# Reordered ScalarE copies in the attention pipeline, and a four-deep x1 ring with a four-step loop in the feed-forward phase

A Trainium2 kernel in raw Bass, reviewed for correctness before it was run.

## The reference

~~~python
import numpy as np
import jax
import jax.numpy as jnp
def _softmax(x, axis=-1):
    return jax.nn.softmax(x, axis=axis)
def _gelu(x):
    return jax.nn.gelu(x, approximate=True)
def _silu(x):
    return jax.nn.silu(x)
def _sigmoid(x):
    return jax.nn.sigmoid(x)
def _layernorm(x, axis=-1, eps=1e-05):
    m = jnp.mean(x, axis=axis, keepdims=True)
    v = jnp.var(x, axis=axis, keepdims=True)
    return (x - m) / jnp.sqrt(v + eps)
def _scatter_add(tgt, idx, src, axis=0):
    return tgt.at[idx].add(src)
def _segment_sum(src, seg, n):
    return jax.ops.segment_sum(src, seg, n)
kernel_name = 'mk_sandwich_d1_jaxref_r2_46a774'
def setup_inputs(seed: int=0):
    np.random.seed(seed)
    _w = jnp.asarray
    def _L0_attn_setup():
        import jax, jax.numpy as jnp
        import numpy as np
        from jax import lax
        B, T, D, H = (4, 2048, 512, 16)
        d = D // H
        key = jax.random.key(seed)
        k0, k1, k2, k3, k4 = jax.random.split(key, 5)
        s = 1.0 / np.sqrt(D)
        x = jax.random.normal(k0, (B, T, D), dtype=jnp.float32)
        Wv = jax.random.normal(k1, (D, D), dtype=jnp.float32) * s
        Wo = jax.random.normal(k2, (D, D), dtype=jnp.float32) * s
        Wg = jax.random.normal(k3, (H, D), dtype=jnp.float32) * s
        Wb = jax.random.normal(k4, (H, D), dtype=jnp.float32) * s
        return {'x': x, 'Wv': Wv, 'Wo': Wo, 'Wg': Wg, 'Wb': Wb}
    _L0_attn_in = _L0_attn_setup()
    def _L0_ffn_setup():
        import jax, jax.numpy as jnp
        import numpy as np
        LN_EPS = 0.001
        EPS = 1e-05
        QB = 128.0
        def ste_round(x):
            return x + jax.lax.stop_gradient(jnp.round(x) - x)
        key = jax.random.key(seed)
        k1, k2 = jax.random.split(key)
        x = jax.random.normal(k1, (4, 4096, 512), dtype=jnp.float32)
        weight = jax.random.normal(k2, (512, 512), dtype=jnp.float32) * 0.02
        ln_gamma = jnp.ones((512,), dtype=jnp.float32)
        ln_beta = jnp.zeros((512,), dtype=jnp.float32)
        return {'x': x, 'weight': weight, 'ln_gamma': ln_gamma, 'ln_beta': ln_beta}
    _L0_ffn_in = _L0_ffn_setup()
    _d = {'L0_attn_x': _L0_attn_in['x'], 'L0_attn_Wv': _L0_attn_in['Wv'], 'L0_attn_Wo': _L0_attn_in['Wo'], 'L0_attn_Wg': _L0_attn_in['Wg'], 'L0_attn_Wb': _L0_attn_in['Wb'], 'L0_ffn_weight': _L0_ffn_in['weight'], 'L0_ffn_ln_gamma': _L0_ffn_in['ln_gamma'], 'L0_ffn_ln_beta': _L0_ffn_in['ln_beta']}
    _x0 = _d['L0_attn_x']
    _d['L0_attn_x'] = jax.random.normal(jax.random.fold_in(jax.random.key(seed), 1), (4, 4096, 512), dtype=_x0.dtype)
    del _x0
    return _d
def reference(L0_attn_x, L0_attn_Wv, L0_attn_Wo, L0_attn_Wg, L0_attn_Wb, L0_ffn_weight, L0_ffn_ln_gamma, L0_ffn_ln_beta):
    def _L0_attn_ref(x, Wv, Wo, Wg, Wb):
        import jax, jax.numpy as jnp
        import numpy as np
        from jax import lax
        B, T, D, H = (4, 2048, 512, 16)
        d = D // H
        Bb, Tt, Dd = x.shape
        dd = Dd // H
        rk = x.reshape(Bb, Tt, H, dd)
        rk = rk / jnp.maximum(jnp.linalg.norm(rk, axis=-1, keepdims=True), 1e-12)
        wk = jnp.pad(rk[:, :-1], ((0, 0), (1, 0), (0, 0), (0, 0)))
        v = (x @ Wv.T).reshape(Bb, Tt, H, dd)
        gate = jax.nn.sigmoid(x @ Wg.T)
        beta = jax.nn.sigmoid(x @ Wb.T)
        def step(S, inp):
            rk_t, wk_t, v_t, g_t, b_t = inp
            pred = jnp.einsum('bhk,bhkd->bhd', wk_t, S)
            err = (v_t - pred) * b_t[..., None]
            S = S + wk_t[..., None] * err[..., None, :]
            o = jnp.einsum('bhk,bhkd->bhd', rk_t, S) * g_t[..., None]
            return (S, o)
        to_time = lambda a: jnp.moveaxis(a, 1, 0)
        xs = (to_time(rk), to_time(wk), to_time(v), to_time(gate), to_time(beta))
        S0 = jnp.zeros((Bb, H, dd, dd), x.dtype)
        _, out = lax.scan(step, S0, xs)
        out = jnp.moveaxis(out, 0, 1).reshape(Bb, Tt, Dd)
        return out @ Wo.T
    def _L0_ffn_ref(x, weight, ln_gamma, ln_beta):
        import jax, jax.numpy as jnp
        import numpy as np
        LN_EPS = 0.001
        EPS = 1e-05
        QB = 128.0
        def ste_round(x):
            return x + jax.lax.stop_gradient(jnp.round(x) - x)
        mu = jnp.mean(x, axis=-1, keepdims=True)
        var = jnp.var(x, axis=-1, keepdims=True)
        xn = (x - mu) * jax.lax.rsqrt(var + LN_EPS) * ln_gamma + ln_beta
        beta = jnp.mean(jnp.abs(weight))
        w_q = jnp.clip(ste_round(weight / (beta + EPS)), -1.0, 1.0)
        gamma = jnp.max(jnp.abs(xn))
        xq = jnp.clip(xn * QB / gamma, -QB + EPS, QB - EPS)
        y = jnp.einsum('bsd,du->bsu', xq, w_q)
        return y * (gamma * beta / QB)
    x = L0_attn_x
    x = x + _layernorm(_L0_attn_ref(_layernorm(x, axis=-1), L0_attn_Wv, L0_attn_Wo, L0_attn_Wg, L0_attn_Wb), axis=-1)
    x = x + _layernorm(_L0_ffn_ref(_layernorm(x, axis=-1), L0_ffn_weight, L0_ffn_ln_gamma, L0_ffn_ln_beta), axis=-1)
    return x
_drawn_inputs = setup_inputs
def setup_inputs(seed=0):
    import zlib
    import numpy as np
    out = dict(_drawn_inputs(seed))
    spreads = {'L0_ffn_ln_gamma': (1.0, 0.2), 'L0_ffn_ln_beta': (0.0, 0.1)}
    factors = {}
    for name, (base, spread) in spreads.items():
        noise = np.random.default_rng([zlib.crc32(name.encode()), seed]).standard_normal(out[name].shape)
        drawn = base * np.exp(spread * noise) if base else spread * noise
        out[name] = jnp.asarray(drawn.astype(out[name].dtype))
    for name, factor in factors.items():
        out[name] = (out[name] * factor).astype(out[name].dtype)
    return out
~~~

## The kernel before

This version deadlocked:

~~~text
DeadlockException: Deadlock detected!
simulate(): machine quiescent with 9 timeline(s) still parked — deadlock:
  core 0 I-2776: parked on SemWait { wait: SyncWait { sync_type: semaphore, id: 157, ant_name: Some("gate_psum"), wait_mode: sem_ge_imm, wait_value: Some(5), wait_reg: None }, receive_overhead_ns: 8 }
  core 0 I-2778: parked on DeviceAcquire { device: Engine { engine: Activation, component: WAIT_STAGE }, role: OTHER, parts: DeviceParts { mask: 65535, mode: 0 } }
  core 0 I-2780: parked on DeviceAcquire { device: Engine { engine: Activation, component: WAIT_STAGE }, role: OTHER, parts: DeviceParts { mask: 65535, mode: 0 } }
  core 0 I-2783: parked on DeviceAcquire { device: Engine { engine: Activation, component: WAIT_STAGE }, role: OTHER, parts: DeviceParts { mask: 65535, mode: 0 } }
  core 0 I-285: parked on SemWait { wait: SyncWait { sync_type: semaphore, id: 139, ant_name: Some("xhat_done"), wait_mode: sem_ge_imm, wait_value: Some(10), wait_reg: None }, receive_overhead_ns: 0 }
  core 0 I-4488: parked on SemWait { wait: SyncWait { sync_type: semaphore, id: 170, ant_name: Some("pred_psum"), wait_mode: sem_ge_imm, wait_value: Some(2), wait_reg: None }, receive_overhead_ns: 11 }
  core 0 I-773: parked on SemWait { wait: SyncWait { sync_type: semaphore, id: 173, ant_name: Some("err_done"), wait_mode: sem_ge_imm, wait_value: Some(1), wait_reg: None }, receive_overhead_ns: 35 }
[cut]
~~~

Parts that the change does not touch are left out, as marked.

~~~python
from contextlib import ExitStack
import concourse.bass as bass
from concourse import mybir
ALU = mybir.AluOpType
ACT = mybir.ActivationFunctionType
AX_X = mybir.AxisListType.X
F32 = mybir.dt.float32
F16 = mybir.dt.float16
I32 = mybir.dt.int32
RMAX = bass.bass_isa.ReduceOp.max
RADD = bass.bass_isa.ReduceOp.add
P = 128
B, T, D, H = 4, 4096, 512, 16
HD = D // H
C = P // B
KB = D // P
NT = T // C
BODY = 8
HALF = C // 2
LN_EPS = 1e-5
FFN_LN_EPS = 1e-3
QB, Q_EPS = 128.0, 1e-5
NORM2_MIN = 1e-24
LN_SHIFT = 40
G = 4
NG = NT // G
PARTS3 = ((0, 0), (0, 1), (1, 0))
def setup(nc, io, k):
    with ExitStack() as ctx:
        def sb(name, shape, dt=F32):
            return ctx.enter_context(nc.sbuf_tensor(name, shape, dt))
        def sem(name):
            return ctx.enter_context(nc.semaphore(name))
# ... lines 34 to 48 left out
        banks = [ctx.enter_context(nc.psum_tensor(f"sbank{i}", [P, D], F32)) for i in range(2)]
# ... lines 50 to 181 left out
LAG_LOAD = 10
LAG_STATS = 9
LAG_XHAT = 8
LAG_TURN = 7
LAG_NORM = 6
LAG_V = 5
LAG_GRAM = 4
LAG_OUT = -1
LAG_RES = -2
LAG_STATS2 = -3
LAG_Z = -4
LAG_XN = -5
LAG_MAX = -6
FIRST, LAST = -LAG_LOAD, NT - 1 - LAG_MAX
def attention(nc, io, k):
    with ExitStack() as ctx:
        def sb(name, shape, dt=F32):
            return ctx.enter_context(nc.sbuf_tensor(name, shape, dt))
        def bank(name):
            return ctx.enter_context(nc.psum_tensor(name, [P, D], F32))
        def sem(name):
            return ctx.enter_context(nc.semaphore(name))
# ... lines 204 to 297 left out
        def _(sp):
# ... lines 299 to 315 left out
            for i in range(4):
                sp.wait_ge(x1_stored[i], 16 * NT // 4)
        @block.gpsimd
        def _(pool):
            pool.memset(state[:, 0, :], 0.0).then_inc(s["state_done"], 1)
            pool.memset(gates[:, BODY - 1, :], 0.0).then_inc(s["first_gate"], 1)
            def step(base, j):
                n, l, live = on(base, j, LAG_XHAT)
                if live:
# ... lines 325 to 327 left out
                    mv, sc = ln_mv[:, l % 2, :], ln_sc[:, l % 2, :]
                    pool.tensor_tensor(sc[:, 2:3], mv[:, 1:2], k["ln_eps"][:, :], ALU.add).then_inc(s["ln_veps"], 1)
                    pool.tensor_tensor(sc[:, 3:4], mv[:, 0:1], k["minus_one"][:, :], ALU.mult).then_inc(s["ln_veps"], 1)
                    wait(pool, s["ln_veps"], n * 2 + 2)
                    pool.tensor_tensor(sc[:, 0:1], sc[:, 2:3], k["neg_half"][:, :], ALU.pow).then_inc(s["ln_rstd"], 1)
                    wait(pool, s["ln_rstd"], n + 1)
                    pool.tensor_tensor(sc[:, 1:2], sc[:, 3:4], sc[:, 0:1], ALU.mult).then_inc(s["ln_scale"], 1)
                n, l, live = on(base, j, LAG_RES)
                if live:
                    wait(pool, s["y_stats"], n + 1)
                    wait(pool, s["yn_done"], n - 1)
                    mv, sc = y_mv[:, l % 2, :], y_sc[:, l % 2, :]
                    pool.tensor_tensor(sc[:, 2:3], mv[:, 1:2], k["attn_eps"][:, :], ALU.add).then_inc(s["y_veps"], 1)
                    pool.tensor_tensor(sc[:, 3:4], mv[:, 0:1], k["minus_one"][:, :], ALU.mult).then_inc(s["y_veps"], 1)
                    wait(pool, s["y_veps"], n * 2 + 2)
                    pool.tensor_tensor(sc[:, 0:1], sc[:, 2:3], k["neg_half"][:, :], ALU.pow).then_inc(s["y_rstd"], 1)
                    wait(pool, s["y_rstd"], n + 1)
                    pool.tensor_tensor(sc[:, 1:2], sc[:, 3:4], sc[:, 0:1], ALU.mult).then_inc(s["y_scale"], 1)
                n, l, live = on(base, j, LAG_Z)
                if live:
                    wait(pool, s["z_stats"], n + 1)
                    wait(pool, s["z_done"], n - 1)
                    mv, sc = z_mv[:, l % 2, :], z_sc[:, l % 2, :]
                    pool.tensor_tensor(sc[:, 2:3], mv[:, 1:2], k["z_gain"][:, :], ALU.mult).then_inc(s["z_gain"], 1)
                    pool.tensor_tensor(sc[:, 3:4], mv[:, 0:1], k["minus_one"][:, :], ALU.mult).then_inc(s["z_veps"], 1)
                    wait(pool, s["z_gain"], n + 1)
                    pool.tensor_tensor(sc[:, 4:5], sc[:, 2:3], k["z_eps"][:, :], ALU.add).then_inc(s["z_veps"], 1)
                    wait(pool, s["z_veps"], n * 2 + 2)
                    pool.tensor_tensor(sc[:, 0:1], sc[:, 4:5], k["neg_half"][:, :], ALU.pow).then_inc(s["z_rstd"], 1)
                    wait(pool, s["z_rstd"], n + 1)
                    pool.tensor_tensor(sc[:, 1:2], sc[:, 3:4], sc[:, 0:1], ALU.mult).then_inc(s["z_scale"], 1)
                    wait(pool, s["z_scale"], n + 1)
                    pool.tensor_copy(k["z_scale"][:, bass.ds(n * 2, 2)], sc[:, 0:2]).then_inc(s["z_kept"], 1)
                n, l, live = on(base, j, LAG_GRAM)
                if live:
# ... lines 363 to 366 left out
                    pool.tensor_tensor(b_mask[:, l % 2, :, :], spread(beta),
                                       k["neg_mask"][:, :].unsqueeze(1).to_broadcast([P, H, C]), ALU.mult).then_inc(s["bmask_done"], 1)
                    pool.tensor_tensor(heads(key_b[:, l, :]), heads(key[:, l % 2, :]), spread(beta),
                                       ALU.mult).then_inc(s["keyb_done"], 1)
# ... lines 371 to 378 left out
                if live:
                    wait(pool, s["err_done"], n + 1)
                    wait(pool, s["o_done"], n)
                    pool.tensor_tensor(pred[:, :], val[:, l, :], err[:, l % 2, :], ALU.subtract).then_inc(s["pred_done"], 1)
                    wait(pool, s["pred_done"], n + 1)
                    wait(pool, s["ot_psum"], n - 1)
                    wait(pool, s["gate_done"], n + 1)
                    pool.tensor_tensor(heads(o_g[:, l % 2, :]), heads(pred[:, :]), spread(gate[:, l, :]),
                                       ALU.mult).then_inc(s["o_done"], 1)
                n, l, live = on(base, j, LAG_XN)
                if live:
# ... lines 390 to 393 left out
                    wait(pool, s["max_done"], n - 1)
                    pool.tensor_tensor(xn[:, l % 2, :], xn_g[:, :], k["beta_bc"][:, :], ALU.add).then_inc(s["xn_done"], 1)
                n, l, live = on(base, j, LAG_RES)
                if live:
# ... lines 398 to 402 left out
                    wait(pool, s["z_done"], n - 3)
                    pool.tensor_tensor(x1[:, l % 4, :], y_n[:, l % 2, :], x_res[:, l % 4, :], ALU.add).then_inc(s["x1_done"], 1)
            run(pool, step)
        @block.scalar
        def _(act):
            def step(base, j):
                n, l, live = on(base, j, LAG_XHAT)
                if live:
# ... lines 411 to 415 left out
                    nc.scalar.activation(x_hat[:, l % 4, :], x_in[:, l % 4, :], ACT.Identity,
                                         scale=sc[:, 0:1], bias=sc[:, 1:2]).then_inc(s["xhat_done"], 1)
                    wait(act, s["ss_sum"], n - 1)
                    nc.scalar.activation(x_sq[:, l % 2, :], x_in[:, l % 4, :], ACT.Square,
                                         scale=sc[:, 0:1], bias=sc[:, 1:2]).then_inc(s["sq_done"], 1)
                n, l, live = on(base, j, LAG_TURN)
                if live:
# ... lines 423 to 425 left out
                    nc.scalar.activation(last, src[:, :, :, 0:1], ACT.Copy)
                    nc.scalar.activation(most, src[:, :, :, 1:C], ACT.Copy).then_inc(s["xt_hi"], 1)
                n, l, live = on(base, j, LAG_NORM)
                if live:
                    wait(act, s["ss_done"], n + 1)
                    wait(act, s["rn0_done"], n)
                    nc.scalar.activation(ss_ln[:, :], ss[:, l % 2, :], ACT.Ln, scale=float(2 ** LN_SHIFT)).then_inc(s["ln_done"], 1)
                    wait(act, s["ln_done"], n + 1)
                    wait(act, s["rn_done"], n - 1)
                    nc.scalar.activation(rn0[:, l % 2, :], ss_ln[:, :], ACT.Exp, scale=-0.5,
                                         bias=k["rn_bias"][:, 0:1]).then_inc(s["rn0_done"], 1)
                n, l, live = on(base, j, LAG_RES)
                if live:
                    wait(act, s["y_scale"], n + 1)
                    wait(act, s["x1_done"], n - 1)
                    sc = y_sc[:, l % 2, :]
                    nc.scalar.activation(y_n[:, l % 2, :], ps_y[:, :], ACT.Identity,
                                         scale=sc[:, 0:1], bias=sc[:, 1:2]).then_inc(s["yn_done"], 1)
                n, l, live = on(base, j, LAG_V)
                if live:
                    wait(act, s["g_psum"], n + 1)
                    wait(act, s["gden_done"], n - 1)
                    nc.scalar.activation(g_exp[:, l % 2, :], ps_g[:, 0:2 * H], ACT.Exp,
                                         scale=k["gate_unit"][:, 0:1]).then_inc(s["gexp_done"], 1)
                    wait(act, s["v_psum"], n + 1)
                    wait(act, s["o_done"], n - 7)
                    wait(act, s["rhs_done"], n - 7)
                    nc.scalar.activation(val[:, l, :], ps_v[:, :], ACT.Copy).then_inc(s["v_done"], 1)
                n, l, live = on(base, j, LAG_GRAM)
                if live:
                    wait(act, s["gate_psum"], n + 1)
                    wait(act, s["o_done"], n - 7)
                    nc.scalar.activation(gate[:, l, :], ps_g[:, 2 * H:3 * H], ACT.Copy).then_inc(s["gate_done"], 1)
                n, l, live = on(base, j, 0)
                if live:
                    wait(act, s["err_psum"], n + 1)
                    wait(act, s["o_done"], n - 1)
                    wait(act, s["s_psum"], n - 1)
                    nc.scalar.activation(err[:, l % 2, :], ps_chain[:, :], ACT.Copy).then_inc(s["err_done"], 1)
                n, l, live = on(base, j, LAG_OUT)
                if live:
                    wait(act, s["ot_psum"], n + 1)
                    wait(act, s["y_psum"], n - 1)
                    nc.scalar.activation(ot[:, l % 2, 0, :, :].rearrange("p k t -> p (k t)"), ps_ot[:, :],
                                         ACT.Copy).then_inc(s["ot_hi"], 1)
                n, l, live = on(base, j, LAG_Z)
                if live:
                    wait(act, s["z_scale"], n + 1)
                    wait(act, s["xng_done"], n - 1)
                    wait(act, s["x1_done"], n + 1)
                    sc = z_sc[:, l % 2, :]
                    nc.scalar.activation(z[:, l % 2, :], x1[:, l % 4, :], ACT.Identity,
                                         scale=sc[:, 0:1], bias=sc[:, 1:2]).then_inc(s["z_done"], 1)
                n, l, live = on(base, j, 0)
                if live:
                    wait(act, s["s_psum"], n + 1)
                    wait(act, s["pred_psum"], n)
                    nc.scalar.activation(state[:, (l + 1) % 2, :], ps_s[:, :], ACT.Copy).then_inc(s["state_done"], 1)
            nc.scalar.preload_act_table_set("natural_log_exp_and_others")
            run(act, step)
        @block.vector
        def _(dve):
# ... lines 488 to 490 left out
            def solve(base, j, part):
# ... lines 492 to 505 left out
                for c in range(cut[part], cut[part + 1]):
# ... lines 507 to 510 left out
                    dve.tensor_tensor(tmp, sys[:, c + 1:C, c:c + 1].to_broadcast(shape),
                                      sys[:, c:c + 1, 0:c].to_broadcast(shape), ALU.mult).then_inc(s["elim_prod"], 1)
                    dve.wait_ge(s["elim_prod"], q * (C - 2) + c)
                    dve.tensor_tensor(dst, dst, tmp, ALU.add).then_inc(s["elim_done"], 1)
                if not first and part == 2:
                    dve.wait_ge(s["elim_done"], q * (C - 2) + (C - 2))
                    wait(dve, s["err_psum"], q * 2 - 2)
                    dve.transpose(t_t[:, ring, :, :, :].rearrange("p a h i -> p i (a h)"), sys[:, :, :]).then_inc(s["tt_done"], 1)
            def step(base, j):
                n, l, live = on(base, j, 0)
                if live:
                    wait(dve, s["pred_psum"], n + 1)
                    wait(dve, s["v_done"], n + 1)
                    wait(dve, s["err_psum"], n - 1)
                    dve.tensor_tensor(rhs[:, l % 2, :], val[:, l, :], ps_chain[:, :], ALU.subtract).then_inc(s["rhs_done"], 1)
                n, l, live = on(base, j, LAG_RES)
                if live:
# ... lines 528 to 539 left out
                if live:
                    dve.bn_aggr(y_mv[:, l % 2, :], y_raw[:, :]).then_inc(s["y_stats"], 1)
                n, l, live = on(base, j, LAG_TURN)
                if live:
# ... lines 544 to 546 left out
                    dve.tensor_tensor(last, src[:, :, :, 0:1], last_hi, ALU.subtract)
                    dve.tensor_tensor(most, src[:, :, :, 1:C], most_hi, ALU.subtract).then_inc(s["xt_lo"], 1)
                solve(base, j, 0)
                n, l, live = on(base, j, LAG_NORM)
                if live:
# ... lines 552 to 561 left out
                    dve.scalar_tensor_tensor(out=rn[:, l % 2, :], in0=t[:, 1, :], scalar=1.5, in1=y,
                                             op0=ALU.add, op1=ALU.mult).then_inc(s["rn_done"], 1)
                n, l, live = on(base, j, LAG_TURN)
                if live:
                    wait(dve, s["sq_done"], n + 1)
                    wait(dve, s["ss_done"], n)
                    dve.tensor_reduce(ss_raw[:, :], heads(x_sq[:, l % 2, :]), AX_X, ALU.add).then_inc(s["ss_sum"], 1)
                    wait(dve, s["ss_sum"], n + 1)
                    wait(dve, s["ln_done"], n - 1)
                    wait(dve, s["rn_half"], n - 1)
                    dve.tensor_scalar(ss[:, l % 2, :], ss_raw[:, :], NORM2_MIN, None, ALU.max).then_inc(s["ss_done"], 1)
                n, l, live = on(base, j, LAG_OUT)
                if live:
                    wait(dve, s["ot_hi"], n + 1)
                    wait(dve, s["y_psum"], n - 1)
                    dve.tensor_tensor(ot[:, l % 2, 1, :, :].rearrange("p k t -> p (k t)"), ps_ot[:, :],
                                      ot[:, l % 2, 0, :, :].rearrange("p k t -> p (k t)"), ALU.subtract).then_inc(s["ot_lo"], 1)
                solve(base, j, 1)
                n, l, live = on(base, j, LAG_V)
                if live:
                    wait(dve, s["gexp_done"], n + 1)
                    wait(dve, s["gates_done"], n)
                    dve.tensor_scalar(g_den[:, :], g_exp[:, l % 2, :], 1.0, None, ALU.add).then_inc(s["gden_done"], 1)
                    wait(dve, s["gden_done"], n + 1)
                    wait(dve, s["gate_psum"], n - 6)
                    wait(dve, s["keyb_done"], n - 7)
                    dve.reciprocal(gates[:, l, :], g_den[:, :]).then_inc(s["gates_done"], 1)
                n, l, live = on(base, j, LAG_GRAM)
                if live:
                    wait(dve, s["gram_psum"], n + 1)
                    wait(dve, s["bmask_done"], n + 1)
                    wait(dve, s["sys_done"], times(base, BODY // 2, (j + LAG_GRAM) // 2))
                    flat = m_t[:, l % 2, :, :].rearrange("p h i -> p (h i)")
                    dve.tensor_tensor(flat, ps_gram[:, :], b_mask[:, l % 2, :, :].rearrange("p h i -> p (h i)"),
# ... lines 596 to 619 left out
                if live:
                    dve.bn_aggr(z_mv[:, l % 2, :], z_raw[:, :]).then_inc(s["z_stats"], 1)
                n, l, live = on(base, j, LAG_STATS)
                if live:
                    dve.bn_aggr(ln_mv[:, l % 2, :], ln_raw[:, :]).then_inc(s["ln_stats"], 1)
            run(dve, step)
        @block.tensor
        def _(pe):
# ... lines 628 to 651 left out
            def step(base, j):
                n, l, live = on(base, j, 0)
                if live:
                    if not on(base, j - 1, LAG_OUT)[2]:
                        chain_ready(base, j)
                    for h, q, e in blocks():
                        last = pe.matmul(ps_chain[q, e], key_t[q, l, h, :], state[q, l % 2, e], start=True, stop=True)
                    last.then_inc(s["pred_psum"], 1)
                n, l, live = on(base, j, LAG_TURN)
                if live:
                    wait(pe, s["xhat_done"], n + 1)
                    wait(pe, s["xt_lo"], n)
                    for kb in range(KB):
                        last = pe.transpose(ps_xt[:, P * kb:P * kb + P], x_hat[:, l % 4, P * kb:P * kb + P], k["ident"][:, :])
                    last.then_inc(s["xt_psum"], 1)
                n, l, live = on(base, j, LAG_V)
                if not live:
                    error_ready(base, j)
                if live:
                    wait(pe, s["xt_lo"], upto(n + 2))
                    wait(pe, s["gate_done"], n - 1)
                    wait(pe, s["gexp_done"], n)
                    for i in range(3 * KB):
                        kb, (a, w) = i // 3, PARTS3[i % 3]
                        last = pe.matmul(ps_g[:, 0:2 * H], xt[:, l % 4, a, kb, :], k["wgb"][:, w, kb, :],
                                         start=(i == 0), stop=(i == 3 * KB - 1))
                    last.then_inc(s["g_psum"], 1)
                    wait(pe, s["v_done"], n)
                    for i in range(3 * KB):
# ... lines 681 to 683 left out
                        last = pe.matmul(ps_v[:, :], xt[:, l % 4, a, kb, :], k["wv"][:, w, kb, :],
                                         start=(i == 0), stop=(i == 3 * KB - 1))
                    last.then_inc(s["v_psum"], 1)
                n, l, live = on(base, j, 0)
                if live:
                    for h, q, e in blocks():
                        last = pe.matmul(ps_chain[q, e], t_t[q, l // 2 % 2, l % 2, h, :], rhs[q, l % 2, e], start=True, stop=True)
                    last.then_inc(s["err_psum"], 1)
                n, l, live = on(base, j, LAG_OUT)
                if not live:
                    gram_ready(base, j)
                if live:
                    wait(pe, s["o_done"], n + 1)
                    wait(pe, s["ot_lo"], n)
                    for kb in range(KB):
                        if kb == KB - 1:
                            gram_ready(base, j)
                        last = pe.transpose(ps_ot[:, P * kb:P * kb + P], o_g[:, l % 2, P * kb:P * kb + P], k["ident"][:, :])
                    last.then_inc(s["ot_psum"], 1)
                n, l, live = on(base, j, LAG_GRAM)
                if live:
                    for h, q, e in blocks():
                        last = pe.matmul(ps_gram[q, e], key_t[q, l, h, :], key_t[q, l, h, :], start=True, stop=True)
                    last.then_inc(s["gram_psum"], 1)
                if not live:
                    update_ready(base, j)
                if live:
# ... lines 711 to 713 left out
                    wait(pe, s["gexp_done"], upto(n + 2))
                    wait(pe, s["gate_done"], n)
                    pe.matmul(ps_g[:, 2 * H:3 * H], k["carry"][:, :], gates[:, (l - 1) % 8, H:2 * H], start=True, stop=False)
                    update_ready(base, j)
                    pe.matmul(ps_g[:, 2 * H:3 * H], k["shift"][:, :], gates[:, l, H:2 * H],
                              start=False, stop=True).then_inc(s["gate_psum"], 1)
                n, l, live = on(base, j, 0)
                if live:
                    for h, q, e in blocks():
                        last = pe.matmul(ps_s[q, e], key_b[q, l, e], err[q, l % 2, e],
                                         start=(isinstance(n, int) and n == 0 and h == 0), stop=True, skip_group_check=True)
                    last.then_inc(s["s_psum"], 1)
                n, l, live = on(base, j, LAG_OUT)
                if live:
                    wait(pe, s["ot_lo"], n + 1)
                    wait(pe, s["yn_done"], n)
                    for i in range(3 * KB):
# ... lines 731 to 733 left out
                        last = pe.matmul(ps_y[:, :], ot[:, l % 2, a, kb, :], k["wo"][:, w, kb, :],
                                         start=(i == 0), stop=(i == 3 * KB - 1))
                    last.then_inc(s["y_psum"], 1)
            run(pe, step)
def feed_forward(nc, io, k):
    with ExitStack() as ctx:
        def sb(name, shape, dt=F32):
            return ctx.enter_context(nc.sbuf_tensor(name, shape, dt))
        def sem(name):
            return ctx.enter_context(nc.semaphore(name))
        top = sb("f_top", [P, 1])
        top_all = sb("f_top_all", [P, 1])
        inv = sb("f_inv", [P, 1])
        q_scale = sb("q_scale", [P, 1])
        gb = sb("f_gb", [P, 2 * KB])
        unit = sb("f_unit", [P, 1])
        down = sb("f_down", [P, 1])
        y_eps = sb("y_eps", [P, 1])
        unit_t = sb("f_unit_t", [P, 1])
        x1 = sb("f_x1", [P, 2, G, D])
        sc = sb("f_sc", [P, 2, G, 2])
        z = sb("f_z", [P, 2, G, D])
        u = sb("f_u", [P, KB, G * P])
        uc = sb("f_uc", [P, KB, G * P])
        xq = sb("f_xq", [P, 2, 2, KB, G * P], F16)
        raw = sb("f_raw", [P, G, 6])
        mv = sb("f_mv", [P, 2, G, 2])
        veps = sb("f_veps", [P, G])
        neg = sb("f_neg", [P, G])
        ysc = sb("f_ysc", [P, 2, G, 2])
        yn = sb("f_yn", [P, G, D])
        res = sb("f_res", [P, 2, G, D])
        ps_z = [ctx.enter_context(nc.psum_tensor(f"ps_z{i}", [P, G * P], F32)) for i in range(KB)]
        ps_f = [ctx.enter_context(nc.psum_tensor(f"ps_f{i}", [P, D], F32)) for i in range(G)]
        loaded = [sem(f"f_loaded{i}") for i in range(2)]
        stored = [sem(f"f_stored{i}") for i in range(2)]
        names = """f_rowtop f_top f_inv f_scaled f_gb f_unit f_sc f_z f_zt f_u f_clip f_hi f_lo f_y
            f_sums f_stats f_veps f_rstd f_ysc f_yn f_res""".split()
        s = {n: sem(n) for n in names}
        def run(eng, step):
            for j in range(-1, 2):
                step(None, j)
            with eng.Fori(1, NG // 2 - 1) as base:
                for i in range(2):
                    step(base, i)
            for j in range(NG - 2, NG + 1):
                step(None, j)
        def on(base, step, lag):
            g = step + lag if base is None else base * 2 + (step + lag)
            return g, (step + lag) % 2, not isinstance(g, int) or 0 <= g < NG
        def wait(eng, semaphore, count):
            if not isinstance(count, int) or count > 0:
                eng.wait_ge(semaphore, count)
        block = ctx.enter_context(nc.Block())
        @block.sync
        def _(sp):
            def step(base, j):
                g, r, live = on(base, j, 1)
                if live:
                    wait(sp, s["f_res"], (g - 1) * G)
                    sp.dma_start(x1[:, r, :, :], k["x1_dram"][bass.ds(g * G, G), :, :].rearrange("g p d -> p g d"))\
                      .then_inc(loaded[r], 16)
                g, r, live = on(base, j, -1)
                if live:
                    sp.wait_ge(s["f_res"], g * G + G)
                    for b in range(B):
                        dst = io["out"][b, bass.ds(g * G * C, G * C), :].rearrange("(g t) d -> t g d", g=G)
                        sp.dma_start(dst, res[C * b:C * b + C, r, :, :]).then_inc(stored[r], 16)
            run(sp, step)
            for r in range(2):
                sp.wait_ge(stored[r], 16 * B * NG // 2)
        @block.gpsimd
        def _(pool):
            pool.wait_ge(s["f_rowtop"], 1)
            pool.partition_all_reduce(top_all[:, :], top[:, :], P, RMAX).then_inc(s["f_top"], 1)
            pool.wait_ge(s["f_unit"], 3)
            def step(base, j):
                g, r, live = on(base, j, -1)
                if not live:
                    return
                pool.wait_ge(s["f_stats"], g * G + G)
                wait(pool, s["f_yn"], (g - 1) * G)
                pool.tensor_tensor(veps[:, :], mv[:, r, :, 1], y_eps[:, 0:1].to_broadcast([P, G]), ALU.add).then_inc(s["f_veps"], 1)
                pool.tensor_tensor(neg[:, :], mv[:, r, :, 0], k["minus_one"][:, 0:1].to_broadcast([P, G]), ALU.mult).then_inc(s["f_veps"], 1)
                pool.wait_ge(s["f_veps"], g * 2 + 2)
                pool.tensor_tensor(ysc[:, r, :, 0], veps[:, :], k["neg_half"][:, 0:1].to_broadcast([P, G]), ALU.pow).then_inc(s["f_rstd"], 1)
                pool.wait_ge(s["f_rstd"], g + 1)
                pool.tensor_tensor(ysc[:, r, :, 1], neg[:, :], ysc[:, r, :, 0], ALU.mult).then_inc(s["f_ysc"], 1)
                for i in range(G):
                    pool.wait_ge(s["f_yn"], g * G + (i + 1))
                    if i == 0 and (not isinstance(g, int) or g >= 2):
                        pool.wait_ge(stored[r], (g - r) * (8 * B))
                    pool.tensor_tensor(res[:, r, i, :], yn[:, i, :], x1[:, r, i, :], ALU.add).then_inc(s["f_res"], 1)
            run(pool, step)
        @block.scalar
        def _(act):
            act.wait_ge(s["f_gb"], 1)
            def step(base, j):
                g, r, live = on(base, j, 0)
                if live:
                    act.wait_ge(s["f_clip"], g + 1)
                    wait(act, s["f_y"], (g - 1) * G)
                    nc.scalar.activation(xq[:, r, 0, :, :], uc[:, :, :], ACT.Copy).then_inc(s["f_hi"], 1)
                g, r, live = on(base, j, 1)
                if live:
                    for kb in range(KB):
                        act.wait_ge(s["f_zt"], g * KB + (kb + 1))
                        if kb == 0:
                            wait(act, s["f_clip"], g)
                        nc.scalar.activation(u[:, kb, :], ps_z[kb][:, :], ACT.Identity, scale=gb[:, kb:kb + 1],
                                             bias=gb[:, KB + kb:KB + kb + 1]).then_inc(s["f_u"], 1)
                g, r, live = on(base, j, -1)
                if live:
                    for i in range(G):
                        if i == 0:
                            act.wait_ge(s["f_ysc"], g + 1)
                        wait(act, s["f_res"], (g - 1) * G + (i + 1))
                        nc.scalar.activation(yn[:, i, :], ps_f[i][:, :], ACT.Identity, scale=ysc[:, r, i, 0:1],
                                             bias=ysc[:, r, i, 1:2]).then_inc(s["f_yn"], 1)
            run(act, step)
        @block.vector
        def _(dve):
            dve.tensor_reduce(top[:, :], k["row_max"][:, :], AX_X, ALU.max).then_inc(s["f_rowtop"], 1)
            dve.wait_ge(s["f_top"], 1)
            dve.reciprocal(inv[:, :], top_all[:, :]).then_inc(s["f_inv"], 1)
            dve.wait_ge(s["f_inv"], 1)
            dve.tensor_scalar(q_scale[:, :], inv[:, :], QB, None, ALU.mult).then_inc(s["f_scaled"], 1)
            dve.tensor_tensor(unit_t[:, :], top_all[:, :], k["w_mean"][:, :], ALU.mult).then_inc(s["f_scaled"], 1)
            dve.wait_ge(s["f_scaled"], 2)
            dve.tensor_scalar(gb[:, :], k["gb_cols"][:, :], q_scale[:, 0:1], None, ALU.mult).then_inc(s["f_gb"], 1)
            dve.tensor_scalar(unit[:, :], unit_t[:, :], 1.0 / QB, None, ALU.mult).then_inc(s["f_unit"], 1)
            dve.wait_ge(s["f_unit"], 1)
            dve.reciprocal(down[:, :], unit[:, :]).then_inc(s["f_unit"], 1)
            dve.wait_ge(s["f_unit"], 2)
            dve.scalar_tensor_tensor(out=y_eps[:, :], in0=down[:, :], scalar=LN_EPS, in1=down[:, :],
                                     op0=ALU.mult, op1=ALU.mult).then_inc(s["f_unit"], 1)
            def step(base, j):
                g, r, live = on(base, j, -1)
                if live:
                    wait(dve, s["f_ysc"], g - 1)
                    for i in range(G):
                        dve.wait_ge(s["f_y"], g * G + (i + 1))
                        wait(dve, s["f_stats"], (g - 1) * G + (i + 1))
                        if i > 0:
                            dve.wait_ge(s["f_sums"], g * G + i)
                        dve.bn_stats(raw[:, i, :], ps_f[i][:, :]).then_inc(s["f_sums"], 1)
                        if i > 0:
                            dve.bn_aggr(mv[:, r, i - 1, :], raw[:, i - 1, :]).then_inc(s["f_stats"], 1)
                    dve.wait_ge(s["f_sums"], g * G + G)
                g, r, live = on(base, j, 1)
                if live:
                    wait(dve, s["f_z"], (g - 1) * G)
                    dve.tensor_copy(sc[:, r, :, :].rearrange("p g c -> p (g c)"),
                                    k["z_scale"][:, bass.ds(g * (2 * G), 2 * G)]).then_inc(s["f_sc"], 1)
                    dve.wait_ge(loaded[r], (g - r) * 8 + 16)
                    wait(dve, s["f_zt"], (g - 1) * KB)
                    dve.wait_ge(s["f_sc"], g + 1)
                    for i in range(G):
                        dve.tensor_scalar(z[:, r, i, :], x1[:, r, i, :], sc[:, r, i, 0:1], sc[:, r, i, 1:2],
                                          ALU.mult, ALU.add).then_inc(s["f_z"], 1)
                g, r, live = on(base, j, -1)
                if live:
                    dve.bn_aggr(mv[:, r, G - 1, :], raw[:, G - 1, :]).then_inc(s["f_stats"], 1)
                g, r, live = on(base, j, 0)
                if live:
                    dve.wait_ge(s["f_u"], g * KB + KB)
                    wait(dve, s["f_lo"], g)
                    wait(dve, s["f_hi"], g)
                    dve.tensor_scalar(uc[:, :, :], u[:, :, :], QB - Q_EPS, -(QB - Q_EPS), ALU.min, ALU.max).then_inc(s["f_clip"], 1)
                    dve.wait_ge(s["f_hi"], g + 1)
                    wait(dve, s["f_y"], (g - 1) * G)
                    dve.tensor_tensor(xq[:, r, 1, :, :], uc[:, :, :], xq[:, r, 0, :, :], ALU.subtract).then_inc(s["f_lo"], 1)
            run(dve, step)
        @block.tensor
        def _(pe):
            def step(base, j):
                g, r, live = on(base, j, 1)
                if live:
                    pe.wait_ge(s["f_z"], g * G + G)
                    for kb in range(KB):
                        wait(pe, s["f_u"], (g - 1) * KB + (kb + 1))
                        for i in range(G):
                            last = pe.transpose(ps_z[kb][:, P * i:P * i + P], z[:, r, i, P * kb:P * kb + P], k["ident"][:, :])
                        last.then_inc(s["f_zt"], 1)
                g, r, live = on(base, j, 0)
                if live:
                    pe.wait_ge(s["f_lo"], g + 1)
                    for i in range(G):
                        wait(pe, s["f_yn"], (g - 1) * G + (i + 1))
                        for m in range(2 * KB):
                            kb, a = m // 2, m % 2
                            last = pe.matmul(ps_f[i][:, :], xq[:, r, a, kb, P * i:P * i + P], k["wq"][:, kb, :],
                                             start=(m == 0), stop=(m == 2 * KB - 1))
                        last.then_inc(s["f_y"], 1)
            run(pe, step)
def build(nc, x, Wv, Wo, Wg, Wb, Wf, gamma, beta, out):
    io = dict(x=x, Wv=Wv, Wo=Wo, Wg=Wg, Wb=Wb, Wf=Wf, gamma=gamma, beta=beta, out=out)
    with ExitStack() as ctx:
        def sb(name, shape, dt=F32):
            return ctx.enter_context(nc.sbuf_tensor(name, shape, dt))
        k = dict(
            ident=sb("ident", [P, P]), shift=sb("shift", [P, P]), carry=sb("carry", [P, P]), neg_mask=sb("neg_mask", [P, C]), neg_half=sb("neg_half", [P, 1]),
            minus_one=sb("minus_one", [P, 1]), ln_eps=sb("ln_eps", [P, 1]), z_gain=sb("z_gain", [P, 1]), z_eps=sb("z_eps", [P, 1]),
            rn_bias=sb("rn_bias", [P, 1]),
            wv=sb("wv", [P, 2, KB, D], F16), wo=sb("wo", [P, 2, KB, D], F16),
            wgb=sb("wgb", [P, 2, KB, 2 * H], F16), wq=sb("wq", [P, KB, D], F16),
            w_mean=sb("w_mean", [P, 1]), attn_eps=sb("attn_eps", [P, 1]), gate_unit=sb("gate_unit", [P, 1]),
            gamma_bc=sb("gamma_bc", [P, D]), beta_bc=sb("beta_bc", [P, D]), gb_cols=sb("gb_cols", [P, 2 * KB]),
            z_scale=sb("z_scale", [P, 2 * NT]),
            row_max=sb("row_max", [P, NT]),
            x1_dram=nc.dram_tensor("x1_scratch", (NT, P, D), F32).ap(),
# ... lines 945 to 948 left out
_INS = ["L0_attn_x", "L0_attn_Wv", "L0_attn_Wo", "L0_attn_Wg", "L0_attn_Wb", "L0_ffn_weight", "L0_ffn_ln_gamma", "L0_ffn_ln_beta"]
def kernel(**inputs):
# ... lines 951 to 956 left out
    for name in _INS:
        a = _np.ascontiguousarray(inputs[name])
        arrays[f"in_{name}"] = a
        args.append(nc.dram_tensor(f"in_{name}", a.shape, _mybir.dt.from_np(a.dtype), kind="ExternalInput").ap())
    out = nc.dram_tensor("out_0", (B, T, D), F32, kind="ExternalOutput").ap()
# ... lines 962 to 965 left out
~~~

## The change

The attention part removes the stall at the first chain step. ScalarE now copies `err` out of PSUM before it waits for the shifted gate, because TensorE finishes that gate only after its update prerequisites are met. The feed-forward part deepens the `x1` load ring from two groups to four, so a load waits on an older group's residual add. Its loop is unrolled by four so that ring indices stay static, and all other two-deep buffers keep their depth through `r % 2`.

~~~diff
--- before.py
+++ after.py
@@ -450,19 +450,19 @@
                     wait(act, s["v_psum"], n + 1)
                     wait(act, s["o_done"], n - 7)
                     wait(act, s["rhs_done"], n - 7)
                     nc.scalar.activation(val[:, l, :], ps_v[:, :], ACT.Copy).then_inc(s["v_done"], 1)
-                n, l, live = on(base, j, LAG_GRAM)
-                if live:
-                    wait(act, s["gate_psum"], n + 1)
-                    wait(act, s["o_done"], n - 7)
-                    nc.scalar.activation(gate[:, l, :], ps_g[:, 2 * H:3 * H], ACT.Copy).then_inc(s["gate_done"], 1)
                 n, l, live = on(base, j, 0)
                 if live:
                     wait(act, s["err_psum"], n + 1)
                     wait(act, s["o_done"], n - 1)
                     wait(act, s["s_psum"], n - 1)
                     nc.scalar.activation(err[:, l % 2, :], ps_chain[:, :], ACT.Copy).then_inc(s["err_done"], 1)
+                n, l, live = on(base, j, LAG_GRAM)
+                if live:
+                    wait(act, s["gate_psum"], n + 1)
+                    wait(act, s["o_done"], n - 7)
+                    nc.scalar.activation(gate[:, l, :], ps_g[:, 2 * H:3 * H], ACT.Copy).then_inc(s["gate_done"], 1)
                 n, l, live = on(base, j, LAG_OUT)
                 if live:
                     wait(act, s["ot_psum"], n + 1)
                     wait(act, s["y_psum"], n - 1)
@@ -749,9 +749,9 @@
         unit = sb("f_unit", [P, 1])
         down = sb("f_down", [P, 1])
         y_eps = sb("y_eps", [P, 1])
         unit_t = sb("f_unit_t", [P, 1])
-        x1 = sb("f_x1", [P, 2, G, D])
+        x1 = sb("f_x1", [P, 4, G, D])
         sc = sb("f_sc", [P, 2, G, 2])
         z = sb("f_z", [P, 2, G, D])
         u = sb("f_u", [P, KB, G * P])
         uc = sb("f_uc", [P, KB, G * P])
@@ -764,24 +764,24 @@
         yn = sb("f_yn", [P, G, D])
         res = sb("f_res", [P, 2, G, D])
         ps_z = [ctx.enter_context(nc.psum_tensor(f"ps_z{i}", [P, G * P], F32)) for i in range(KB)]
         ps_f = [ctx.enter_context(nc.psum_tensor(f"ps_f{i}", [P, D], F32)) for i in range(G)]
-        loaded = [sem(f"f_loaded{i}") for i in range(2)]
+        loaded = [sem(f"f_loaded{i}") for i in range(4)]
         stored = [sem(f"f_stored{i}") for i in range(2)]
         names = """f_rowtop f_top f_inv f_scaled f_gb f_unit f_sc f_z f_zt f_u f_clip f_hi f_lo f_y
             f_sums f_stats f_veps f_rstd f_ysc f_yn f_res""".split()
         s = {n: sem(n) for n in names}
         def run(eng, step):
-            for j in range(-1, 2):
+            for j in range(-1, 4):
                 step(None, j)
-            with eng.Fori(1, NG // 2 - 1) as base:
-                for i in range(2):
+            with eng.Fori(1, NG // 4 - 1) as base:
+                for i in range(4):
                     step(base, i)
-            for j in range(NG - 2, NG + 1):
+            for j in range(NG - 4, NG + 1):
                 step(None, j)
         def on(base, step, lag):
-            g = step + lag if base is None else base * 2 + (step + lag)
-            return g, (step + lag) % 2, not isinstance(g, int) or 0 <= g < NG
+            g = step + lag if base is None else base * 4 + (step + lag)
+            return g, (step + lag) % 4, not isinstance(g, int) or 0 <= g < NG
         def wait(eng, semaphore, count):
             if not isinstance(count, int) or count > 0:
                 eng.wait_ge(semaphore, count)
         block = ctx.enter_context(nc.Block())
@@ -789,17 +789,17 @@
         def _(sp):
             def step(base, j):
                 g, r, live = on(base, j, 1)
                 if live:
-                    wait(sp, s["f_res"], (g - 1) * G)
+                    wait(sp, s["f_res"], (g - 3) * G)
                     sp.dma_start(x1[:, r, :, :], k["x1_dram"][bass.ds(g * G, G), :, :].rearrange("g p d -> p g d"))\
                       .then_inc(loaded[r], 16)
                 g, r, live = on(base, j, -1)
                 if live:
                     sp.wait_ge(s["f_res"], g * G + G)
                     for b in range(B):
                         dst = io["out"][b, bass.ds(g * G * C, G * C), :].rearrange("(g t) d -> t g d", g=G)
-                        sp.dma_start(dst, res[C * b:C * b + C, r, :, :]).then_inc(stored[r], 16)
+                        sp.dma_start(dst, res[C * b:C * b + C, r % 2, :, :]).then_inc(stored[r % 2], 16)
             run(sp, step)
             for r in range(2):
                 sp.wait_ge(stored[r], 16 * B * NG // 2)
         @block.gpsimd
@@ -812,19 +812,19 @@
                 if not live:
                     return
                 pool.wait_ge(s["f_stats"], g * G + G)
                 wait(pool, s["f_yn"], (g - 1) * G)
-                pool.tensor_tensor(veps[:, :], mv[:, r, :, 1], y_eps[:, 0:1].to_broadcast([P, G]), ALU.add).then_inc(s["f_veps"], 1)
-                pool.tensor_tensor(neg[:, :], mv[:, r, :, 0], k["minus_one"][:, 0:1].to_broadcast([P, G]), ALU.mult).then_inc(s["f_veps"], 1)
+                pool.tensor_tensor(veps[:, :], mv[:, r % 2, :, 1], y_eps[:, 0:1].to_broadcast([P, G]), ALU.add).then_inc(s["f_veps"], 1)
+                pool.tensor_tensor(neg[:, :], mv[:, r % 2, :, 0], k["minus_one"][:, 0:1].to_broadcast([P, G]), ALU.mult).then_inc(s["f_veps"], 1)
                 pool.wait_ge(s["f_veps"], g * 2 + 2)
-                pool.tensor_tensor(ysc[:, r, :, 0], veps[:, :], k["neg_half"][:, 0:1].to_broadcast([P, G]), ALU.pow).then_inc(s["f_rstd"], 1)
+                pool.tensor_tensor(ysc[:, r % 2, :, 0], veps[:, :], k["neg_half"][:, 0:1].to_broadcast([P, G]), ALU.pow).then_inc(s["f_rstd"], 1)
                 pool.wait_ge(s["f_rstd"], g + 1)
-                pool.tensor_tensor(ysc[:, r, :, 1], neg[:, :], ysc[:, r, :, 0], ALU.mult).then_inc(s["f_ysc"], 1)
+                pool.tensor_tensor(ysc[:, r % 2, :, 1], neg[:, :], ysc[:, r % 2, :, 0], ALU.mult).then_inc(s["f_ysc"], 1)
                 for i in range(G):
                     pool.wait_ge(s["f_yn"], g * G + (i + 1))
                     if i == 0 and (not isinstance(g, int) or g >= 2):
-                        pool.wait_ge(stored[r], (g - r) * (8 * B))
-                    pool.tensor_tensor(res[:, r, i, :], yn[:, i, :], x1[:, r, i, :], ALU.add).then_inc(s["f_res"], 1)
+                        pool.wait_ge(stored[r % 2], (g - r % 2) * (8 * B))
+                    pool.tensor_tensor(res[:, r % 2, i, :], yn[:, i, :], x1[:, r, i, :], ALU.add).then_inc(s["f_res"], 1)
             run(pool, step)
         @block.scalar
         def _(act):
             act.wait_ge(s["f_gb"], 1)
@@ -832,9 +832,9 @@
                 g, r, live = on(base, j, 0)
                 if live:
                     act.wait_ge(s["f_clip"], g + 1)
                     wait(act, s["f_y"], (g - 1) * G)
-                    nc.scalar.activation(xq[:, r, 0, :, :], uc[:, :, :], ACT.Copy).then_inc(s["f_hi"], 1)
+                    nc.scalar.activation(xq[:, r % 2, 0, :, :], uc[:, :, :], ACT.Copy).then_inc(s["f_hi"], 1)
                 g, r, live = on(base, j, 1)
                 if live:
                     for kb in range(KB):
                         act.wait_ge(s["f_zt"], g * KB + (kb + 1))
@@ -847,10 +847,10 @@
                     for i in range(G):
                         if i == 0:
                             act.wait_ge(s["f_ysc"], g + 1)
                         wait(act, s["f_res"], (g - 1) * G + (i + 1))
-                        nc.scalar.activation(yn[:, i, :], ps_f[i][:, :], ACT.Identity, scale=ysc[:, r, i, 0:1],
-                                             bias=ysc[:, r, i, 1:2]).then_inc(s["f_yn"], 1)
+                        nc.scalar.activation(yn[:, i, :], ps_f[i][:, :], ACT.Identity, scale=ysc[:, r % 2, i, 0:1],
+                                             bias=ysc[:, r % 2, i, 1:2]).then_inc(s["f_yn"], 1)
             run(act, step)
         @block.vector
         def _(dve):
             dve.tensor_reduce(top[:, :], k["row_max"][:, :], AX_X, ALU.max).then_inc(s["f_rowtop"], 1)
@@ -877,33 +877,33 @@
                         if i > 0:
                             dve.wait_ge(s["f_sums"], g * G + i)
                         dve.bn_stats(raw[:, i, :], ps_f[i][:, :]).then_inc(s["f_sums"], 1)
                         if i > 0:
-                            dve.bn_aggr(mv[:, r, i - 1, :], raw[:, i - 1, :]).then_inc(s["f_stats"], 1)
+                            dve.bn_aggr(mv[:, r % 2, i - 1, :], raw[:, i - 1, :]).then_inc(s["f_stats"], 1)
                     dve.wait_ge(s["f_sums"], g * G + G)
                 g, r, live = on(base, j, 1)
                 if live:
                     wait(dve, s["f_z"], (g - 1) * G)
-                    dve.tensor_copy(sc[:, r, :, :].rearrange("p g c -> p (g c)"),
+                    dve.tensor_copy(sc[:, r % 2, :, :].rearrange("p g c -> p (g c)"),
                                     k["z_scale"][:, bass.ds(g * (2 * G), 2 * G)]).then_inc(s["f_sc"], 1)
-                    dve.wait_ge(loaded[r], (g - r) * 8 + 16)
+                    dve.wait_ge(loaded[r], (g - r) * 4 + 16)
                     wait(dve, s["f_zt"], (g - 1) * KB)
                     dve.wait_ge(s["f_sc"], g + 1)
                     for i in range(G):
-                        dve.tensor_scalar(z[:, r, i, :], x1[:, r, i, :], sc[:, r, i, 0:1], sc[:, r, i, 1:2],
+                        dve.tensor_scalar(z[:, r % 2, i, :], x1[:, r, i, :], sc[:, r % 2, i, 0:1], sc[:, r % 2, i, 1:2],
                                           ALU.mult, ALU.add).then_inc(s["f_z"], 1)
                 g, r, live = on(base, j, -1)
                 if live:
-                    dve.bn_aggr(mv[:, r, G - 1, :], raw[:, G - 1, :]).then_inc(s["f_stats"], 1)
+                    dve.bn_aggr(mv[:, r % 2, G - 1, :], raw[:, G - 1, :]).then_inc(s["f_stats"], 1)
                 g, r, live = on(base, j, 0)
                 if live:
                     dve.wait_ge(s["f_u"], g * KB + KB)
                     wait(dve, s["f_lo"], g)
                     wait(dve, s["f_hi"], g)
                     dve.tensor_scalar(uc[:, :, :], u[:, :, :], QB - Q_EPS, -(QB - Q_EPS), ALU.min, ALU.max).then_inc(s["f_clip"], 1)
                     dve.wait_ge(s["f_hi"], g + 1)
                     wait(dve, s["f_y"], (g - 1) * G)
-                    dve.tensor_tensor(xq[:, r, 1, :, :], uc[:, :, :], xq[:, r, 0, :, :], ALU.subtract).then_inc(s["f_lo"], 1)
+                    dve.tensor_tensor(xq[:, r % 2, 1, :, :], uc[:, :, :], xq[:, r % 2, 0, :, :], ALU.subtract).then_inc(s["f_lo"], 1)
             run(dve, step)
         @block.tensor
         def _(pe):
             def step(base, j):
@@ -912,18 +912,18 @@
                     pe.wait_ge(s["f_z"], g * G + G)
                     for kb in range(KB):
                         wait(pe, s["f_u"], (g - 1) * KB + (kb + 1))
                         for i in range(G):
-                            last = pe.transpose(ps_z[kb][:, P * i:P * i + P], z[:, r, i, P * kb:P * kb + P], k["ident"][:, :])
+                            last = pe.transpose(ps_z[kb][:, P * i:P * i + P], z[:, r % 2, i, P * kb:P * kb + P], k["ident"][:, :])
                         last.then_inc(s["f_zt"], 1)
                 g, r, live = on(base, j, 0)
                 if live:
                     pe.wait_ge(s["f_lo"], g + 1)
                     for i in range(G):
                         wait(pe, s["f_yn"], (g - 1) * G + (i + 1))
                         for m in range(2 * KB):
                             kb, a = m // 2, m % 2
-                            last = pe.matmul(ps_f[i][:, :], xq[:, r, a, kb, P * i:P * i + P], k["wq"][:, kb, :],
+                            last = pe.matmul(ps_f[i][:, :], xq[:, r % 2, a, kb, P * i:P * i + P], k["wq"][:, kb, :],
                                              start=(m == 0), stop=(m == 2 * KB - 1))
                         last.then_inc(s["f_y"], 1)
             run(pe, step)
 def build(nc, x, Wv, Wo, Wg, Wb, Wf, gamma, beta, out):
~~~

## The check

The check is the build for the chip, then a run in the instruction-level simulator with its race detector on. The run must end, and the outputs must be finite and agree with the reference within bounds. The ways it can end:

A. it passes
B. a data race: two accesses to the same memory (SBUF, PSUM or DRAM) that nothing orders, a PSUM bank conflict among them
C. a semaphore race: a wait that different increments can meet, or an increment or clear that is not ordered with a wait and can change what the wait sees
D. deadlock or hang: instructions wait on each other for ever, whether the build finds the cycle, the simulator stops, or the run times out
E. NaN or inf turns up in an output or on the way
F. wrong values: finite, but they differ from the reference by more than the check allows
G. a read of memory that was never written or still holds another tile's data, or an access out of bounds
H. the build refuses the kernel: no space, an operand or instruction that the hardware rules do not allow, or a check of the builder such as low-precision accumulation
I. the chip stops the program with an error

## The review, before the run

**Old deadlock.** At j=0 ScalarE waited for `gate_psum` >= 5. The matmul that gives the fifth increment sits behind `update_ready(base, j)`. That helper is not shown, but it must cover `err_done` for the `ps_s` matmuls. In the old order `err_done` came after the gate copy on ScalarE, which closes the cycle.

In the new order `err` needs only `err_psum`, `o_done` n-1 and `s_psum` n-1. TensorE issues the err matmul before the gate matmuls, so the cycle is cut.

**New cycles in attention.** The gate copy of tile j+4 now follows err of tile j.
- TensorE's V part waits `gate_done` n-1 = j+4, which is the previous step's copy.
- The carry matmul waits `gate_done` n = j+4, also the previous step's copy.
- The carry matmul's `gexp_done` upto(n+2) is tile j+5, which ScalarE makes earlier in the same step.
- Pool needs `gate_done` n+1 for a tile copied four steps before.
- `ot_hi` still follows the gate copy. The DVE work behind it (`ot_lo`, then `gates`) feeds the gate matmul of the next step, not this one.

No cycle is visible.

**Attention buffers.** Nothing leaned on err coming after the gate copy.
- `gate` is an eight-deep ring guarded by `o_done` n-7.
- `err` keeps its two guards.
- The `ps_g` bank has explicit waits in both directions (`gate_done`, `gexp_done`). Only waits stand between the carry and shift matmuls, so that accumulation group stays intact.
- `ps_chain` is reused behind `chain_ready`, which is not shown and not changed.

**Feed-forward trips.** NG = 32. The steps are -1..3, then `Fori(1, 7)` gives 4..27, then 28..32. Each step runs once. The ring index `(step + lag) % 4` equals g % 4 because base contributes a multiple of 4; lag -1 at step 0 gives 3, as it should.

**`x1` ring.** Load g overwrites group g-4. `wait(sp, s["f_res"], (g - 3) * G)` means groups 0..g-4 have been added. That add depends through yn, stats, matmul, transpose and z on the DVE read of the same slot, so both readers are ordered. For g <= 3 the wait is skipped and the slot is fresh.

**Counts.**
- `loaded[r]` holds 16(g//4+1) after load g, and the wait is (g-r)*4+16, the same number. Load g+4 comes after group g was consumed, so each semaphore has one load in flight. That matches the advice of the Trainium skill's "DMA: Bandwidth & Descriptors" page.
- `stored[r % 2]` gains 64 per group. The wait `(g - r % 2) * (8 * B)` is 32(g - g%2), all stores up to g-2. The final wait of 1024 equals 16 groups times 64.

**Hidden reliance on the old, stricter load wait.** Every two-deep buffer has its own guard.
- `z`: `f_zt` (g-1)*KB.
- `sc`: `f_z` (g-1)*G.
- `xq`: `f_y` (g-1)*G.
- `mv`: `f_ysc` g-1.
- `ysc`: `f_yn` (g-1)*G.
- `res`: `stored`.

The single buffers `u`, `uc`, `yn` and `raw`, and banks `ps_z` and `ps_f`, also keep explicit waits. Every `r` on a two-deep tensor became `r % 2`; only `x1` and `loaded` use plain `r`.

**Feed-forward progress.** Load j+1 follows the store of group j-2 on SP, which needs only step j-1 work on the other engines. No wait points forward.

**Space and limits.** `x1` grows from 16 to 32 KiB per partition. Feed-forward then takes about 104 KiB plus about 28 KiB of constants, within the roughly 208 KiB of the "SBUF — State Buffer" page. PSUM uses 4+4 banks. Two more semaphores bring this phase to 27.

**Numerics.** Arithmetic is unchanged, and every group is loaded before it is read.

**Least trusted place.** The wait helpers on TensorE (`update_ready`, `chain_ready`, `gram_ready`, `error_ready`) are hidden. The old run stopped at the first chain step, so everything from there on is unproven by that run.

Chances: A 0.77, B 0.06, C 0.03, D 0.08, E 0.01, F 0.02, G 0.01, H 0.02, I 0.00.

Forecast: A.

## The result

The version passed the check.

## Why

**The old cycle, in code order.** On ScalarE, within one step, the gate copy with `wait(act, s["gate_psum"], n + 1)` came before the `err` copy that gives `err_done`. On TensorE the err matmul comes first, then the gram matmuls, the carry matmul, `update_ready(base, j)`, and last the shift matmul that gives `gate_psum`.

The old log shows a wait for `gate_psum` at 5. With `n + 1` = 5, n is 4, and with `LAG_GRAM = 4` that is j = 0, the first step with a live `err`. The log also shows a wait for `err_done` at 1. ScalarE stood at the gate copy and could not reach the `err` copy behind it. The fifth gate matmul most likely stood behind `update_ready` for that same `err_done`.

The log names no engine for the `err_done` waiter, and the body of `update_ready` is among the lines left out. That half of the cycle is therefore inferred. The move fits it: `err` now needs `err_psum`, which TensorE gives before the gate matmuls, and the run ends.

**No new cycle.** At step j the V part waits `gate_done` at `n - 1` = j+4 and the carry matmul waits it at `n` = j+4. Both mean tiles up to j+3, copied in the previous step. Had the V part waited for `n`, it would need this step's gate copy. That copy needs this step's gate matmuls, which come after the V part, so that slip would close a loop in either order.

**The `x1` ring.** Load g overwrites group g-4. `wait(sp, s["f_res"], (g - 3) * G)` covers groups 0 to g-4. SP has a stronger guard too: in the step before, its store waited `g * G + G` for group g-3. A somewhat weaker load wait would thus have been masked. It also means the load leaves only after group g-3 is added, so three slots would be enough.

**DMA counts.** `loaded[r]` is waited at `(g - r) * 4 + 16`. For g = 4 that is 32, after two loads. Keeping the factor 8 would give 48, which needs load 8. That load needs group 4 itself finished, so the phase would hang.

`stored[r % 2]` is waited at `(g - r % 2) * (8 * B)`. For g = 6 that is 192, three groups of 64. Keeping `g - r` would give 128, which does not count the store of group 4.

**Indices and trips.** Steps -1..3, 4..27 and 28..32 each run once, and base adds a multiple of 4, so the ring index is static. A plain `r` left on a two-deep tensor would have indexed slot 2 or 3 of an axis of size 2.

**Two-deep buffers.** Each keeps its own wait, for example `f_zt` at `(g - 1) * KB` before `z`, and `f_y` at `(g - 1) * G` before `xq`. None relied on the stricter old load wait.

**Not settled.** No run shown has the attention move alone, or the old feed-forward loop behind an attention phase that finishes. The old stop explains only the attention change. Any gain in time from the deeper ring is not shown.

## On a chip

The pass is one run under the simulator's timing with its race detector on, and no run on a chip is shown. The PSUM page of the Trainium skill says that mistakes in the accumulation bits raise no error on silicon, so the long accumulation into `ps_s`, with `start` only at `n == 0 and h == 0`, would still need a comparison with the reference there. That rests on the skill page and the code.

## The review in hindsight

The forecast was right. The deciding step was to list both engines' code order: beyond the work of earlier steps `err` waits only for `err_psum`, and "TensorE issues the err matmul before the gate matmuls, so the cycle is cut." It then tested the printed `gate_done` waits for a dependence on the same step, and found j+4, the previous step's copy, in both of TensorE's and an older tile in Pool's.

The feed-forward part was closed with numbers: 16(g//4+1) against `(g-r)*4+16`, and 32(g - g%2) against 64 per group.

One small gap remains. The review treats `(g - 3) * G` as the guard of the ring. It also notes that "Load j+1 follows the store of group j-2 on SP", but only as a question of progress. Put together, these show that the load's own wait is already implied by the earlier store wait, and that one of the four slots adds no prefetch depth. This affects depth and time, not correctness.

It named the hidden wait helpers as the least trusted place, which was fair, since one of them, `update_ready`, most likely holds the other half of the old cycle.

## What to carry to other kernels

When an in-order engine's waits are reordered, write each engine's instructions for one step in code order, and check that every wait is met by an earlier step or by work that does not sit behind the waiter. When a ring is deepened, recompute each count that used the ring index: here `loaded` changed its factor, while `stored` kept its factor and needed `r % 2`. Check as well whether an earlier wait on the same issuing engine already bounds the prefetch, because the extra slot may then bring nothing.
